# A change to a kernel

A Trainium2 kernel in raw Bass. Each change is traced through the code before it is run; then its result is given, and at the end why.

## The inputs

From the reference program:

~~~python
kernel_name = 'mk_cond_seq_d2_seqx_r8_a44a9b'
~~~

The reference program's inputs, by name, type and shape:

~~~text
x: float32 [16, 128, 128]
cond_1024: float32 [16, 128]
mask_BxS_bk1: bool [16, 128]
L0_cond_norm1_w: float32 [128]
L0_cond_film1_w: float32 [128, 256]
L0_cond_film1_b: float32 [256]
L0_cond_q_w: float32 [128, 128]
L0_cond_q_b: float32 [128]
L0_cond_k_w: float32 [128, 128]
L0_cond_k_b: float32 [128]
L0_cond_v_w: float32 [128, 128]
L0_cond_v_b: float32 [128]
L0_cond_proj_w: float32 [128, 128]
L0_cond_proj_b: float32 [128]
L0_cond_norm2_w: float32 [128]
L0_cond_film2_w: float32 [128, 256]
L0_cond_film2_b: float32 [256]
L0_cond_mlp_w1: float32 [128, 512]
L0_cond_mlp_b1: float32 [512]
L0_cond_mlp_w2: float32 [512, 128]
L0_cond_mlp_b2: float32 [128]
L1_cond_qkv_w: float32 [384, 128]
L1_cond_qkv_b: float32 [384]
L1_cond_proj_w: float32 [128, 128]
L1_cond_proj_b: float32 [128]
L1_cond_fc1_w: float32 [512, 128]
L1_cond_fc1_b: float32 [512]
L1_cond_fc2_w: float32 [128, 512]
L1_cond_fc2_b: float32 [128]
L1_cond_ada_w: float32 [768, 128]
L1_cond_ada_b: float32 [768]
~~~

## The kernel

This version passes the check below. Parts that the changes do not touch are left out, as marked.

~~~python
from contextlib import ExitStack
import concourse.bass as bass
from concourse import mybir
F32 = mybir.dt.float32
F32R = mybir.dt.float32r
BF16 = mybir.dt.bfloat16
I32 = mybir.dt.int32
ALU = mybir.AluOpType
ACT = mybir.ActivationFunctionType
AX = mybir.AxisListType
B, N, C = 16, 128, 128
H, HD = 16, 8
F = 4 * C
FC = F // C
G = 4
# ... lines 16 to 18 left out
MROW = 12
# ... lines 20 to 33 left out
def build(nc, x, weights, rows, mask, mask_t, gates, out):
    with ExitStack() as ctx:
        def sb(name, shape, dt=F32):
            return ctx.enter_context(nc.sbuf_tensor(name, shape, dt))
        def sem(name):
            return ctx.enter_context(nc.semaphore(name))
        W = sb("W", [128, W_ALL])
        R = sb("R", [128, R_ALL])
        xs = sb("xs", [N, B, C])
        xb = sb("xb", [N, B, C])
# ... lines 44 to 52 left out
        ident = sb("ident", [128, 128])
        identb = sb("identb", [128, 128], BF16)
        xn = [sb(f"xn{u}", [N, G, C]) for u in range(2)]
# ... lines 56 to 65 stand in the diff
        arden = sb("arden", [N, 2, G])
        wvp = sb("wvp", [C, C])
# ... lines 68 to 76 left out
        gate = sb("gate", [N, B, 2, C])
        pbias1 = sb("pbias1", [N, C])
        bcol1 = sb("bcol1", [C, N])
        gtmp = sb("gtmp", [N, G, C])
        mask_i = sb("mask_i", [128, B, N], I32)
        maskt_i = sb("maskt_i", [N, B], I32)
        valid = sb("valid", [N, B])
        mod32 = sb("mod32", [128, 32])
        sel_f = sb("sel_f", [128, 4])
        row_amp = sb("row_amp", [128, 1])
# ... lines 87 to 93 stand in the diff
        qbv = [sb(f"qbv{u}", [N, C]) for u in range(2)]
        qk = [sb(f"qk{u}", [N, 2, H, HD]) for u in range(2)]
# ... lines 96 to 107 stand in the diff
        onT = [sb(f"onT{u}", [C, N]) for u in range(2)]
        attn = [sb(f"attn{u}", [N, C]) for u in range(2)]
        ps = ctx.enter_context(nc.psum_tensor("ps", [128, 8, 512], F32))
        def bank(i):
            return ps[:, i, :].rearrange("p (g n) -> p g n", g=G)
# ... lines 113 to 115 left out
        def row(name, size=C, at=0):
# ... lines 117 to 120 left out
        COL = {"q_b": 0, "k_b": 1, "v_b": 2, "n1": 3, "n2": 4, "film1": 5, "film2": 7, "mlp_b1": 9}
        COL1 = {"ada": 0, "v_b": 6, "fc1": 7}
# ... lines 123 to 132 stand in the diff
        PER_GROUP = 2 * G + 2
        def stats_end(k, g):
            return PER_GROUP * (G * k + g + 1)
        def settled(eng):
            eng.sem_inc(s["settled"], 1)
        def batch(t, b):
            return t[:, bass.ds(b, 1), :].rearrange("p a c -> p (a c)")
        block = ctx.enter_context(nc.Block())
        @block.sync
        def _(sp):
            sp.dma_start(xs[:, 0:G], x[:, 0:G]).then_inc(s["x_in0"], 16)
            for n, (a, b) in enumerate((("q", "x_end"), ("ada", "qkv"), ("mlp1", "m_end"), ("qkv", None))):
                a, b = W_AT[a], W_AT[b] if b else W_ALL
                sp.dma_start(W[:, a:b], weights[:, a:b]).then_inc(s[("w_attn0", "w_ada", "w_mlp0", "w_block1")[n]], 16)
                if n == 0:
                    for g in range(1, 4):
                        sp.dma_start(xs[:, G * g:G * g + G], x[:, G * g:G * g + G]).then_inc(s[f"x_in{g}"], 16)
# ... lines 150 to 152 left out
            sp.dma_start(gate[:], gates.rearrange("b f -> (b f)").partition_broadcast(128)).then_inc(s["gate_in"], 16)
# ... lines 154 to 158 left out
        def _(pe):
            mm = nc.tensor.matmul
            def transposes(dst, src, signal):
                for j in range(G):
                    ins = nc.tensor.transpose(dst[:, j], src[:, j], ident[:])
# ... lines 164 to 167 left out
            def a_qkv(g):
# ... lines 169 to 173 left out
                for j in range(G):
                    ins = mm(bank(3)[:, j], hT[u][:, j], wvp[:], start=True, stop=True, skip_group_check=True)
                ins.then_inc(s["a_V"], 1)
            def a_scores(g):
# ... lines 178 to 180 left out
                for j in range(G):
                    ins = mm(bank(4 + 3 * u)[:, j], qT[u][:, j], kT[u][:, j], start=True, stop=True, skip_group_check=True)
# ... lines 183 to 187 left out
            def a_weighted(g):
# ... lines 189 to 191 left out
                for j in range(G):
                    ins = mm(bank(6)[:, j], pT0[g % 2][:, j], v0[g % 2][:, j], start=True, stop=True, skip_group_check=True)
                ins.then_inc(s["a_PV"], 1)
            def m_norm(p, g, t_bank):
                pe.wait_ge(s[p + "xn"], g + 1)
                if g:
                    pe.wait_ge(s[p + "h"], g)
                transposes(bank(t_bank), xn[g % 2], s[p + "T"])
            def m_up(p, g, w1, h_bank, chunks=range(FC)):
                for f in chunks:
# ... lines 202 to 205 left out
                    mm(ps[:, h_bank + f, :], w(w1, C, C * f), hT[g % 2][:], start=True, stop=True).then_inc(s[p + "M1"], 1)
            def m_down(p, g, w2, o_bank):
# ... lines 208 to 210 left out
                for j in range(G):
                    for f in range(FC):
                        ins = mm(bank(o_bank)[:, j], hid[g % 2][:, f, j], w(w2, C, C * f),
                                 start=(f == 0), stop=(f == FC - 1), skip_group_check=True)
                ins.then_inc(s[p + "M2"], 1)
            def front_a(b, u):
                pe.wait_ge(s["c_xc"], b + 1)
                nc.tensor.transpose(ps[:, 6, 0:N], xc[u][:], ident[:]).then_inc(s["c_Tx"], 1)
            def front_b(b, u):
                pe.wait_ge(s["c_h"], b + 1)
                mm(ps[:, 4, 0:2 * C], hc[u][:], w("qkv", 2 * C), start=True, stop=True).then_inc(s["c_QK"], 1)
                mm(ps[:, 7, 0:C], hc[u][:], w("qkv", C, 2 * C), start=True, stop=True).then_inc(s["c_V"], 1)
            def split_rows(u, n, t):
                return qkx[u][:, n].rearrange("n (t r) s d -> n t (r s d)", t=4)[:, t]
            def front_q(b, u):
                pe.wait_ge(s["c_lo"], 2 * b + 1)
                for t in range(4):
                    ins = nc.tensor.transpose(bank(6)[:, t], split_rows(u, 0, t), ident[:])
# ... lines 229 to 274 stand in the diff
                    pe.wait_ge(s["c_v"], b + 1)
                    if not isinstance(b, int) or b:
# ... lines 277 to 286 stand in the diff
                pe.wait_ge(s["c_oT"], b + 1)
                for e in range(2):
                    ins = nc.tensor.transpose(ps[:, 5, 128 * e:128 * e + 128], oT[u][:, e], ident[:])
                ins.then_inc(s["c_T2"], 1)
            def back_b(b, u):
                pe.wait_ge(s["c_on"], b + 1)
                nc.tensor.transpose(ps[:, 4, 0:N], on[u][:].rearrange("n h d -> n (h d)"), ident[:]).then_inc(s["c_T3"], 1)
# ... lines 294 to 324 stand in the diff
                ins = mm(ps[:, 7, B * j:B * j + B], w(("film1", "film2")[j // 2], C, C * (j % 2)), w("cond", B),
                         start=(j == 0), stop=True, skip_group_check=True)
            ins.then_inc(s["film_mm"], 1)
# ... lines 328 to 330 left out
            mm(ps[:, 6, 0:C], w("vt"), w("proj"), start=True, stop=True).then_inc(s["wvp_mm"], 1)
            pe.wait_ge(s["bcol_ok"], 1)
            mm(ps[:, 5, 0:C], bcol[:], w("proj"), start=True, stop=True).then_inc(s["wvp_mm"], 1)
# ... lines 334 to 349 left out
            m_norm("b_", 1, 0)
# ... lines 351 to 353 left out
            pe.wait_ge(s["w_ada"], 16)
            pe.wait_ge(s["silu_ok"], 1)
# ... lines 356 to 361 stand in the diff
                         skip_group_check=True)
            ins.then_inc(s["gate_mm"], 1)
# ... lines 364 to 367 left out
            mm(ps[:, 6, 0:C], bcol1[:], w("proj1"), start=True, stop=True).then_inc(s["bias_mm"], 1)
            m_norm("b_", 2, 0)
            m_down("b_", 0, "mlp2", 5)
            m_up("b_", 2, "mlp1", 1)
            m_norm("b_", 3, 0)
# ... lines 373 to 377 left out
            front_a(0, 0)
            pe.wait_ge(s["b_gelu"], 4 * FC)
            front_b(0, 0)
# ... lines 381 to 395 stand in the diff
            m_norm("d_", 1, 6)
            back_a(B - 1, 1)
            m_up("d_", 0, "fc1", 0, range(2))
            back_b(B - 1, 1)
            m_up("d_", 0, "fc1", 0, range(2, 4))
            back_c(B - 1, 1)
            m_up("d_", 1, "fc1", 0)
            m_norm("d_", 2, 6)
            m_down("d_", 0, "fc2", 7)
# ... lines 405 to 411 left out
        def _(act):
            a = nc.scalar.activation
            act.dma_start(W[:, 0:W_AT["q"]], weights[:, 0:W_AT["q"]]).then_inc(s["w_film"], 16)
            act.dma_start(R[:, :], rows.partition_broadcast(128)).then_inc(s["rows_in"], 16)
            act.dma_start(mask_i[:], mask.rearrange("b n -> (b n)").partition_broadcast(128)).then_inc(s["mask_in"], 16)
            act.dma_start(maskt_i[:], mask_t).then_inc(s["mask_in"], 16)
            act.wait_ge(s["w_film"], 16)
            a(cond_e[:], w("cond", B), ACT.Exp, scale=-1.0).then_inc(s["silu_e"], 1)
            def affine(p, g, k, src):
                act.wait_ge(s[p + "T"], g + 1)
                for j in range(G):
                    b = G * g + j
                    ins = a(hT[g % 2][:, j], src[:, j], ACT.Identity, bias=shift[:, k, b:b + 1],
# ... lines 425 to 463 left out
            def front_h(b, u):
                act.wait_ge(s["c_Tx"], b + 1)
                act.wait_ge(s["ada_ok"], 1)
                a(hc[u][:], ps[:, 6, 0:N], ACT.Identity, bias=shift[:, 2, bass.ds(b, 1)],
                  scale=scale[:, 2, bass.ds(b, 1)]).then_inc(s["c_h"], 1)
            def front_v(b, u):
                act.wait_ge(s["c_V"], b + 1)
                v = ps[:, 7, 0:C].rearrange("n (a k d) -> n a k d", k=2, d=HD)
                slots = vx[u][:].rearrange("n (a z) -> n a z", z=64)
                for k in range(2):
                    ins = a(slots[:, :, 48 * k:48 * k + HD], v[:, :, k], ACT.Copy)
                ins.then_inc(s["c_v"], 1)
            def front_hi(b, u):
                for n, (ready, slots, signal) in enumerate((("c_q", slice(0, 2), "c_hiq"), ("c_k", slice(0, 4, 2), "c_hik"))):
                    act.wait_ge(s[ready], b + 1)
                    a(qkx[u][:, n, :, slots].bitcast(F32R), qk[u][:, n].unsqueeze(2).broadcast_to((N, H, 2, HD)),
                      ACT.Copy).then_inc(s[signal], 1)
# ... lines 481 to 486 stand in the diff
                    a(pT[u][:, 2 * e:2 * e + 2], ps[:, 2 * e:2 * e + 2, :].rearrange("n r (t q) -> n r t q", t=4),
                      ACT.Exp, scale=HD ** -0.5).then_inc(s["c_exp"], 1)
# ... lines 489 to 517 stand in the diff
            gelus("d_", 0, ACT.Gelu_apprx_tanh, "cols1", COL1["fc1"], 0)
            gelus("d_", 1, ACT.Gelu_apprx_tanh, "cols1", COL1["fc1"], 0)
            affine("d_", 2, 3, bank(6))
            gelus("d_", 2, ACT.Gelu_apprx_tanh, "cols1", COL1["fc1"], 0)
            affine("d_", 3, 3, bank(6))
            gelus("d_", 3, ACT.Gelu_apprx_tanh, "cols1", COL1["fc1"], 0)
        @block.vector
        def _(dve):
            v = nc.vector
            v.memset(half[:], -0.5).then_inc(s["half_ok"], 1)
            def statistics(k, g):
                ok = s["stats_ok"]
                base = stats_end(k, g) - PER_GROUP
                if base:
                    dve.wait_ge(ok, base)
                for j in range(G):
                    v.bn_stats(bn[:, j], xs[:, G * g + j]).then_inc(ok, 1)
                for j in range(G):
                    dve.wait_ge(ok, base + j + 1)
                    v.bn_aggr(agg[:, j], bn[:, j]).then_inc(ok, 1)
                ve = var_eps[:, k, G * g:G * g + G]
                dve.wait_ge(ok, base + 2 * G)
# ... lines 540 to 547 left out
            def m_norm(p, k, g):
                dve.wait_ge(s[p + "pow"], g + 1)
                if g > 1:
                    dve.wait_ge(s[p + "T"], g - 1)
                for j in range(G):
                    b = G * g + j
                    if k == 1:
                        ins = v.tensor_scalar(xn[g % 2][:, j], xs[:, b], rstd[:, 1, b:b + 1], None, ALU.mult)
                    else:
                        ins = v.tensor_scalar(xn[g % 2][:, j], xs[:, b], mean[:, 1, b:b + 1], rstd[:, 3, b:b + 1],
                                              ALU.subtract, ALU.mult)
                ins.then_inc(s[p + "xn"], 1)
# ... lines 560 to 626 left out
            def b_residual(g):
# ... lines 628 to 630 left out
                v.tensor_tensor(xs[:, b:b + G], bank(5), xb[:, b:b + G], ALU.add).then_inc(s["b_res"], 1)
                dve.wait_ge(s["b_res"], g + 1)
                statistics(2, g)
            def d_residual(g):
# ... lines 635 to 638 left out
                v.tensor_tensor(gmul[g % 2][:], bank(7), gate[:, b:b + G, 1, :], ALU.mult).then_inc(s["d_gm"], 1)
                dve.wait_ge(s["d_gm"], g + 1)
                dve.wait_ge(s["d_xb"], g + 1)
                v.tensor_tensor(xs[:, b:b + G], gmul[g % 2][:], xb[:, b:b + G], ALU.add).then_inc(s["d_res"], 1)
            dve.wait_ge(s["a_res"], 12)
            statistics(1, 2)
# ... lines 645 to 651 stand in the diff
                                      1.0 if n < 2 else 0.0, ALU.add, ALU.add)
            ins.then_inc(s["ada_ok"], 1)
            dve.wait_ge(s["gate_mm"], 1)
# ... lines 655 to 662 stand in the diff
            v.tensor_scalar(row_amp[:], mod32[:, MROW:MROW + 1], -MASKED, None, ALU.mult)
            v.tensor_scalar(row_neg[:], mod32[:, MROW:MROW + 1], MASKED, None, ALU.mult).then_inc(s["selc_ok"], 1)
            dve.wait_ge(s["bias_mm"], 1)
            v.tensor_tensor(pbias1[:], ps[:, 6, 0:C], row("proj1_b"), ALU.add).then_inc(s["pbias_ok"], 1)
            b_residual(0)
            m_norm("b_", 1, 3)
            b_residual(1)
            b_residual(2)
            def front_x(b, u):
                if not isinstance(b, int) or b >= 2:
                    dve.wait_ge(s["c_Tx"], b - 1)
                settled(dve)
                v.tensor_scalar(xc[u][:], batch(xs, b), mean[:, 0, bass.ds(b, 1)], rstd[:, 2, bass.ds(b, 1)],
                                ALU.subtract, ALU.mult).then_inc(s["c_xc"], 1)
            def front_qk(b, u):
                dve.wait_ge(s["c_QK"], b + 1)
                dve.wait_ge(s["c_qbv"], b + 1)
                settled(dve)
                v.scalar_tensor_tensor(out=qk[u][:, 0].rearrange("n h d -> n (h d)"), in0=ps[:, 4, 0:C],
                                       scalar=valid[:, bass.ds(b, 1)], in1=qbv[u][:], op0=ALU.mult, op1=ALU.add)\
                    .then_inc(s["c_q"], 1)
                v.tensor_tensor(qk[u][:, 1].rearrange("n h d -> n (h d)"), ps[:, 4, C:2 * C], row("qk_b", C, C), ALU.add)\
                    .then_inc(s["c_k"], 1)
# ... lines 686 to 699 stand in the diff
                dve.wait_ge(s["c_nm"], 4 * b + 1)
                settled(dve)
                v.scalar_tensor_tensor(out=rest, in0=m, scalar=valid[:, bass.ds(b, 1)], in1=nm[u][:, :, 0:4],
                                       op0=ALU.mult, op1=ALU.subtract).then_inc(s["c_nm"], 1)
                dve.wait_ge(s["c_nm"], 4 * b + 2)
                v.tensor_copy(nm[u][:, :, 4:8], rest).then_inc(s["c_nm"], 1)
                dve.wait_ge(s["c_nm"], 4 * b + 3)
# ... lines 707 to 713 stand in the diff
                v.reciprocal(rden[u][:], o[:, :, HD]).then_inc(s["c_rden"], 1)
                dve.wait_ge(s["c_rden"], b + 1)
                v.tensor_tensor(on[u][:], o[:, :, 0:HD], rden[u][:].unsqueeze(2).broadcast_to((N, 16, HD)), ALU.mult)\
                    .then_inc(s["c_on"], 1)
            def turned_o(b, u):
                dve.wait_ge(s["c_T3"], b + 1)
                v.tensor_copy(onT[u][:], ps[:, 4, 0:N]).then_inc(s["c_onT"], 1)
            def gated(b, u):
                dve.wait_ge(s["c_pr"], b + 1)
                dve.wait_ge(s["gate_in"], 16)
                settled(dve)
                v.tensor_tensor(attn[u][:], ps[:, 5, 0:C], gate[:, bass.ds(b, 1), 0, :].rearrange("p a c -> p (a c)"),
                                ALU.mult).then_inc(s["c_at"], 1)
            def next_statistics(b):
                dve.wait_ge(s["c_res"], b + 1)
                settled(dve)
                v.bn_stats(bn_c[:], batch(xs, b)).then_inc(s["c_st"], 1)
                dve.wait_ge(s["c_st"], 4 * b + 1)
                settled(dve)
                v.bn_aggr(agg_c[:], bn_c[:]).then_inc(s["c_st"], 1)
                dve.wait_ge(s["c_st"], 4 * b + 2)
# ... lines 735 to 774 stand in the diff
            m_norm("d_", 3, 2)
            next_statistics(B - 1)
            d_residual(0)
            m_norm("d_", 3, 3)
# ... lines 779 to 782 left out
        def _(pool):
            p = nc.gpsimd
            for m in (ident, identb):
                p.memset(m[:], 0.0).then_inc(s["ident_ok"], 1)
            pool.wait_ge(s["ident_ok"], 2)
# ... lines 788 to 793 stand in the diff
                else:
                    pool.wait_ge(s["c_st"], 4 * G * (g + 1))
# ... lines 796 to 798 left out
            def bias_add(g, bias, signal):
                b = G * g
                p.tensor_tensor(xb[:, b:b + G], xs[:, b:b + G], bias.unsqueeze(1).broadcast_to((N, G, C)), ALU.add)\
                    .then_inc(signal, 1)
            def a_norm(g):
# ... lines 804 to 807 left out
                for j in range(G):
                    b = G * g + j
                    ins = p.tensor_scalar(xn[g % 2][:, j], xs[:, b], rstd[:, 0, b:b + 1], 0.0, ALU.mult, ALU.add)
                ins.then_inc(s["a_xn"], 1)
# ... lines 812 to 814 left out
            p.tensor_scalar(bcol[:], ident[:], 0.0, col("cols0", COL["v_b"]), ALU.mult, ALU.add).then_inc(s["bcol_ok"], 1)
# ... lines 816 to 825 left out
            p.tensor_scalar(bcol1[:], ident[:], 0.0, col("cols1", COL1["v_b"]), ALU.mult, ALU.add).then_inc(s["bcol_ok"], 1)
# ... lines 827 to 830 left out
                pool.wait_ge(s["a_res"], G * (g + 1))
                bias_add(g, row("mlp_b2"), s["b_xb"])
            for u in range(2):
                p.memset(vx[u][:], 0.0).then_inc(s["c_vinit"], 1)
                p.memset(nm[u][:], 0.0).then_inc(s["c_vinit"], 1)
            pool.wait_ge(s["c_vinit"], 4)
            for u in range(2):
# ... lines 838 to 863 stand in the diff
                    pool.wait_ge(s[signal], b + 1)
                    p.tensor_tensor(qkx[u][:, n, :, lo].bitcast(F32R), qk[u][:, n].unsqueeze(2).broadcast_to((N, H, 2, HD)),
                                    qkx[u][:, n, :, hi], ALU.subtract).then_inc(s["c_lo"], 1)
            def residual(b, u):
                pool.wait_ge(s["c_at"], b + 1)
# ... lines 869 to 879 stand in the diff
            pool.wait_ge(s["gate_in"], 16)
# ... lines 881 to 897 stand in the diff
                                ALU.mult).then_inc(s["d_gp"], 1)
                pool.wait_ge(s["d_gp"], g + 1)
                p.tensor_tensor(xb[:, b:b + G], xs[:, b:b + G], gtmp[:], ALU.add).then_inc(s["d_xb"], 1)
                pool.wait_ge(s["d_xb"], g + 1)
# ... lines 902 to 908 stand in the diff
            root(3, 3, s["d_pow"])
            for g in range(1, 4):
                d_bias(g)
def kernel(**inputs):
    import numpy as np
    import concourse.bacc as bacc
    from concourse.bass_utils import run_bass_kernel_spmd
    a = {k: np.asarray(v) for k, v in inputs.items()}
    l0 = {k[8:]: v for k, v in a.items() if k.startswith("L0_cond_")}
    l1 = {k[8:]: v for k, v in a.items() if k.startswith("L1_cond_")}
# ... lines 919 to 926 stand in the diff
                         l0["film2_b"], l0["mlp_b1"]),
# ... lines 928 to 936 stand in the diff
    in_map = {
        "x": np.ascontiguousarray(a["x"].transpose(1, 0, 2)),
        "weights": np.ascontiguousarray(np.concatenate([packed[n] for n, size in _W if size], axis=1)),
        "rows": np.concatenate([l0["proj_b"], l0["mlp_b2"], l1["qkv_b"][:2 * C], l1["proj_b"], l1["fc2_b"],
                                ada_b[2], ada_b[5]]),
        "mask": a["mask_BxS_bk1"].astype(np.int32),
        "mask_t": np.ascontiguousarray(a["mask_BxS_bk1"].T).astype(np.int32),
# ... lines 944 to 951 left out
~~~

## The check

Each version is built for the chip and then run in the instruction-level simulator with its race detector on. The run must end, and the outputs must be finite and agree with the reference within bounds. A version can fail by a data race, a semaphore race, a deadlock, NaN or inf, wrong values, a read of memory that it has not written, or a refusal by the build. The simulator fills memory that was never written with NaN and refuses most reads of bytes that still belong to an earlier tile.

## Change 1, to the kernel above

~~~diff
--- before.py
+++ after.py
@@ -56,10 +56,8 @@
         hT = [sb(f"hT{u}", [C, G, N]) for u in range(2)]
         scale = sb("scale", [C, 4, B])
         shift = sb("shift", [C, 4, B])
-        qT = [sb(f"qT{u}", [C, G, N]) for u in range(2)]
-        kT = [sb(f"kT{u}", [C, G, N]) for u in range(2)]
-        v0 = [sb(f"av{u}", [N, G, C]) for u in range(2)]
-        p0 = [sb(f"ap{u}", [N, G, N]) for u in range(2)]
+        shared = sb("shared", [128, 8, G, N])
+        qT, kT, v0, p0 = ([shared[:, 2 * n + u] for u in range(2)] for n in range(4))
         pT0 = [sb(f"apT{u}", [N, G, N]) for u in range(2)]
         amax = sb("amax", [N, 2, G])
         aden = sb("aden", [N, 2, G])
@@ -87,7 +85,12 @@
         row_neg = sb("row_neg", [128, 1])
         mask_term = sb("mask_term", [128, B, N], BF16)
         sel_base = sb("sel_base", [128, 4, N], BF16)
-        pick_mask = sb("pick_mask", [128, N], BF16)
+        upto = sb("upto", [128, 128])
+        mask_b = sb("mask_b", [128, B, N], BF16)
+        first = sb("first", [N, B])
+        nofirst = [sb(f"nofirst{u}", [N, N]) for u in range(2)]
+        keep = [sb(f"keep{u}", [N, N]) for u in range(2)]
+        turn_k = [sb(f"turn_k{u}", [N, N], F32R) for u in range(2)]
         sel = [sb(f"sel{u}", [128, 4, N], BF16) for u in range(2)]
         xc = [sb(f"xc{u}", [N, C]) for u in range(2)]
         hc = [sb(f"hc{u}", [C, N]) for u in range(2)]
@@ -96,12 +99,14 @@
         qkx = [sb(f"qkx{u}", [N, 2, H, 4, HD]) for u in range(2)]
         qxT = [sb(f"qxT{u}", [128, 4, N], F32R) for u in range(2)]
         kxT = [sb(f"kxT{u}", [128, 4, N], F32R) for u in range(2)]
+        qdiag = [sb(f"qdiag{u}", [128, 4, 4, N], F32R) for u in range(2)]
+        kdiag = [sb(f"kdiag{u}", [128, 4, 4, N], F32R) for u in range(2)]
         vx = [sb(f"vx{u}", [N, 8 * 64]) for u in range(2)]
         nmax = [sb(f"nmax{u}", [N, 16]) for u in range(2)]
         mrest = [sb(f"mrest{u}", [N, 16]) for u in range(2)]
         nm = [sb(f"nm{u}", [N, 4, 32], BF16) for u in range(2)]
         nmT = [sb(f"nmT{u}", [128, N], BF16) for u in range(2)]
-        pT = [sb(f"pT{u}", [N, 4, 4, N]) for u in range(2)]
+        pT = [shared[:, 4 * u:4 * u + 4] for u in range(2)]
         oT = [sb(f"oT{u}", [128, 2, N]) for u in range(2)]
         rden = [sb(f"rden{u}", [N, 16]) for u in range(2)]
         on = [sb(f"on{u}", [N, 16, HD]) for u in range(2)]
@@ -123,10 +128,10 @@
         names = """settled x_in0 x_in1 x_in2 x_in3 w_film w_attn0 w_ada w_mlp0 w_block1 rows_in mask_in gate_out gate_in y_out
             ident_ok half_ok stats_ok film_mm film_one film_ok silu_e silu_one silu_ok
             ada_mm ada_ok gate_mm gate_ok bias_mm wvp_mm wvp_ok bias_ok bcol_ok pbias_ok
-            valid_ok mod32_ok selc_ok mterm_ok selbase_ok pick_ok c_vinit
+            valid_ok mod32_ok selc_ok mterm_ok selbase_ok upto_ok maskb_ok diag_ok c_first c_keep c_turn c_vinit
             a_pow a_xn a_xb a_T a_h a_Q a_K a_V a_qT a_kT a_v a_S a_max a_exp a_PT a_pT a_PV a_rden a_res
             b_pow b_xn b_xb b_T b_h b_M1 b_gelu b_M2 b_res
-            c_pow c_xb c_gp c_nv c_sel c_qbv c_xc c_Tx c_h c_QK c_V c_q c_k c_v c_hiq c_hik c_lo c_Tq c_Tk c_qT c_kT
+            c_pow c_xb c_gp c_nv c_sel c_qbv c_xc c_Tx c_h c_QK c_V c_q c_k c_v c_hiq c_hik c_lo c_Tq c_Tk c_qT c_kT c_qd c_kd
             c_S c_max c_nm c_NT c_nmT c_ST c_exp c_PV c_oT c_T2 c_rden c_on c_T3 c_onT c_pr c_at c_res c_st
             d_pow d_xn d_xb d_T d_h d_M1 d_gelu d_M2 d_gm d_gp d_res""".split()
         s = {n: sem(n) for n in names}
@@ -229,46 +234,45 @@
                 ins.then_inc(s["c_Tq"], 1)
             def front_k(b, u):
                 pe.wait_ge(s["c_lo"], 2 * b + 2)
+                pe.wait_ge(s["c_turn"], b + 1)
                 pe.wait_ge(s["c_v"], b + 1)
                 for t in range(4):
-                    ins = nc.tensor.transpose(bank(7)[:, t], split_rows(u, 1, t), ident[:])
+                    ins = mm(bank(7)[:, t], split_rows(u, 1, t).bitcast(F32R), turn_k[u][:], start=True, stop=True,
+                             skip_group_check=True)
                 ins.then_inc(s["c_Tk"], 1)
             def rows_of(r):
                 return slice(32 * r, 32 * r + 32)
-            def scores(b, u, e, first):
-                if e == 0:
-                    pe.wait_ge(s["c_sel"], b + 1)
-                if not first:
-                    pe.wait_ge(s["c_exp"], 2 * b + e - 1)
-                for r in (2 * e, 2 * e + 1):
-                    mm(ps[:, r, :], pick_mask[rows_of(r), :], sel[u][rows_of(r)], start=True, stop=False,
-                       skip_group_check=True)
-                if e == 0:
-                    pe.wait_ge(s["c_qT"], b + 1)
-                    pe.wait_ge(s["c_kT"], b + 1)
+            def scores(b, u, back):
+                pe.wait_ge(s["c_qT"], b + 1)
+                pe.wait_ge(s["c_kd"], b + 1)
                 for t in range(4):
-                    for r in (2 * e, 2 * e + 1):
-                        ins = mm(bank(r)[:, t], qxT[u][rows_of(r), t], kxT[u][rows_of(r), t], start=False, stop=True,
+                    if back and t % 2 == 0:
+                        pe.wait_ge(s["c_exp"], 2 * b + t // 2 - 1)
+                    ins = mm(ps[:, t, :], qxT[u][:, t], kdiag[u][:, t], start=True, stop=True)
+                    if t % 2:
+                        ins.then_inc(s["c_S"], 1)
+            def scores_t(b, u):
+                pe.wait_ge(s["c_kT"], b + 1)
+                pe.wait_ge(s["c_qd"], b + 1)
+                for t in range(4):
+                    if t % 2 == 0:
+                        pe.wait_ge(s["c_max"], 2 * b + t // 2 + 1)
+                    mm(ps[:, t, :], kxT[u][:, t], qdiag[u][:, t], start=True, stop=False, skip_group_check=True)
+            def turn_maxima(b, u, front):
+                if front:
+                    pe.wait_ge(s["c_k"], b + 2)
+                pe.wait_ge(s["c_nm"], 4 * b + 4)
+                nc.tensor.transpose(ps[:, 4, 256:256 + N // 2].bitcast(BF16), nm[u][:].rearrange("n r k -> n (r k)"),
+                                    identb[:]).then_inc(s["c_NT"], 1)
+            def subtract_maxima(b, u):
+                pe.wait_ge(s["c_nmT"], b + 1)
+                pe.wait_ge(s["c_sel"], b + 1)
+                for t in range(4):
+                    for r in range(4):
+                        ins = mm(bank(t)[:, r], sel[u][rows_of(r), t], nmT[u][rows_of(r), :], start=False, stop=True,
                                  skip_group_check=True)
-                ins.then_inc(s["c_S"], 1)
-            def scores_t(b, u, e):
-                pe.wait_ge(s["c_max"], 2 * b + e + 1)
-                for t in range(4):
-                    for r in (2 * e, 2 * e + 1):
-                        mm(bank(r)[:, t], kxT[u][rows_of(r), t], qxT[u][rows_of(r), t], start=(t == 0), stop=False,
-                           skip_group_check=True)
-            def turn_maxima(b, u):
-                pe.wait_ge(s["c_nm"], 4 * b + 4)
-                nc.tensor.transpose(ps[:, 6, 0:N // 2].bitcast(BF16), nm[u][:].rearrange("n r k -> n (r k)"),
-                                    identb[:]).then_inc(s["c_NT"], 1)
-            def subtract_maxima(b, u, e):
-                if e == 0:
-                    pe.wait_ge(s["c_nmT"], b + 1)
-                for t in range(4):
-                    for r in (2 * e, 2 * e + 1):
-                        ins = mm(bank(r)[:, t], sel[u][rows_of(r), t], nmT[u][rows_of(r), :], start=False, stop=True,
-                                 skip_group_check=True)
-                ins.then_inc(s["c_ST"], 1)
+                    if t % 2:
+                        ins.then_inc(s["c_ST"], 1)
             def weighted(b, u, e):
                 pe.wait_ge(s["c_exp"], 2 * b + e + 1)
                 if e == 0:
@@ -277,10 +281,11 @@
                         pe.wait_ge(s["c_at"], b)
                     else:
                         pe.wait_ge(s["b_res"], 4)
-                v = vx[u][:].rearrange("n (e t s c) -> n e t s c", e=2, t=4, s=2)
+                v = vx[u][:].rearrange("n (e j s c) -> n e j s c", e=2, j=4, s=2)
+                p = pT[u].rearrange("n (e t) (k s) q -> n e (t k) s q", e=2, k=2)
                 for s2 in range(2):
-                    for t in range(4):
-                        ins = mm(ps[32 * t:32 * t + 32, 5, N * e:N * e + N], v[:, e, t, s2], pT[u][:, 2 * e + s2, t],
+                    for j in range(4):
+                        ins = mm(ps[32 * j:32 * j + 32, 5, N * e:N * e + N], v[:, e, j, s2], p[:, e, j, s2],
                                  start=(s2 == 0), stop=(s2 == 1), skip_group_check=True)
                 ins.then_inc(s["c_PV"], 1)
             def back_a(b, u):
@@ -294,31 +299,28 @@
             def back_c(b, u):
                 pe.wait_ge(s["c_onT"], b + 1)
                 mm(ps[:, 5, 0:C], onT[u][:], w("proj1"), start=True, stop=True).then_inc(s["c_pr"], 1)
-            def step(b, u, first=False, last=False):
-                scores(b, u, 0, first)
-                scores(b, u, 1, first)
-                if not last:
-                    front_a(b + 1, 1 - u)
-                if not first:
+            def step(b, u, back=True, front=True, ahead=True):
+                scores(b, u, back)
+                if front:
+                    front_b(b + 1, 1 - u)
+                if back:
                     weighted(b - 1, 1 - u, 0)
                     weighted(b - 1, 1 - u, 1)
-                if not last:
-                    front_b(b + 1, 1 - u)
-                scores_t(b, u, 0)
-                turn_maxima(b, u)
-                scores_t(b, u, 1)
-                subtract_maxima(b, u, 0)
-                subtract_maxima(b, u, 1)
-                if not first:
+                scores_t(b, u)
+                if back:
                     back_a(b - 1, 1 - u)
-                if not last:
+                if front:
                     front_q(b + 1, 1 - u)
-                    pe.wait_ge(s["c_k"], b + 2)
-                if not first:
+                turn_maxima(b, u, front)
+                subtract_maxima(b, u)
+                if back:
                     back_b(b - 1, 1 - u)
-                if not last:
+                if front:
                     front_k(b + 1, 1 - u)
-                if not first:
+                if ahead:
+                    pe.wait_ge(s["c_qT"], b + 2)
+                    front_a(b + 2, u)
+                if back:
                     back_c(b - 1, 1 - u)
             pe.wait_ge(s["w_film"], 16)
             for j in range(4):
@@ -356,6 +358,9 @@
             for n, j in enumerate((1, 4, 0, 3)):
                 ins = mm(ps[:, 6, B * n:B * n + B], w("ada", C, C * j), silu[:], start=(n == 0), stop=True,
                          skip_group_check=True)
+            pe.wait_ge(s["upto_ok"], 2)
+            pe.wait_ge(s["valid_ok"], 1)
+            ins = mm(ps[:, 6, 4 * B:5 * B], upto[:], valid[:], start=False, stop=True, skip_group_check=True)
             ins.then_inc(s["ada_mm"], 1)
             for n, j in enumerate((2, 5)):
                 ins = mm(ps[0:B, 7, C * n:C * n + C], silu[:], w("ada", C, C * j), start=(n == 0), stop=True,
@@ -381,15 +386,16 @@
             m_down("b_", 3, "mlp2", 5)
             front_q(0, 0)
             front_k(0, 0)
-            pe.wait_ge(s["pick_ok"], 1)
+            pe.wait_ge(s["c_qT"], 1)
+            front_a(1, 1)
             pe.wait_ge(s["c_vinit"], 8)
-            step(0, 0, first=True)
+            step(0, 0, back=False)
             step(1, 1)
             with pe.Fori(0, B // 2 - 2) as i:
                 step(2 * i + 2, 0)
                 step(2 * i + 3, 1)
-            step(B - 2, 0)
-            step(B - 1, 1, last=True)
+            step(B - 2, 0, ahead=False)
+            step(B - 1, 1, front=False, ahead=False)
             m_norm("d_", 0, 6)
             weighted(B - 1, 1, 0)
             weighted(B - 1, 1, 1)
@@ -481,6 +487,12 @@
             def front_q(b, u):
                 act.wait_ge(s["c_Tq"], b + 1)
                 a(qxT[u][:], bank(6), ACT.Copy).then_inc(s["c_qT"], 1)
+            def front_qdiag(b, u):
+                act.wait_ge(s["c_qT"], b + 1)
+                for r in range(4):
+                    rows = slice(32 * r, 32 * r + 32)
+                    ins = a(qdiag[u][rows, :, r], qxT[u][rows], ACT.Copy)
+                ins.then_inc(s["c_qd"], 1)
             def weights_of(b, u):
                 for e in range(2):
                     act.wait_ge(s["c_ST"], 2 * b + e + 1)
@@ -489,29 +501,34 @@
             def back_o(b, u):
                 act.wait_ge(s["c_PV"], 2 * b + 2)
                 a(oT[u][:], ps[:, 5, 0:2 * N].rearrange("p (e n) -> p e n", e=2), ACT.Copy).then_inc(s["c_oT"], 1)
-            def step(b, u, first=False, last=False):
-                if not last:
-                    front_h(b + 1, 1 - u)
-                if not first:
-                    back_o(b - 1, 1 - u)
-                if not last:
+            def step(b, u, back=True, front=True, ahead=True):
+                if front:
                     front_v(b + 1, 1 - u)
                     front_hi(b + 1, 1 - u)
+                if back:
+                    back_o(b - 1, 1 - u)
+                if front:
+                    front_q(b + 1, 1 - u)
                 weights_of(b, u)
-                if not last:
-                    front_q(b + 1, 1 - u)
+                if front:
+                    front_qdiag(b + 1, 1 - u)
+                if ahead:
+                    front_h(b + 2, u)
             front_h(0, 0)
             act.wait_ge(s["c_vinit"], 4)
             front_v(0, 0)
             front_hi(0, 0)
             front_q(0, 0)
-            step(0, 0, first=True)
+            act.wait_ge(s["diag_ok"], 4)
+            front_qdiag(0, 0)
+            front_h(1, 1)
+            step(0, 0, back=False)
             step(1, 1)
             with act.Fori(0, B // 2 - 2) as i:
                 step(2 * i + 2, 0)
                 step(2 * i + 3, 1)
-            step(B - 2, 0)
-            step(B - 1, 1, last=True)
+            step(B - 2, 0, ahead=False)
+            step(B - 1, 1, front=False, ahead=False)
             affine("d_", 0, 3, bank(6))
             back_o(B - 1, 1)
             affine("d_", 1, 3, bank(6))
@@ -645,7 +662,12 @@
             m_norm("b_", 1, 2)
             dve.wait_ge(s["a_res"], 16)
             statistics(1, 3)
+            dve.wait_ge(s["mask_in"], 32)
+            v.tensor_copy(valid[:], maskt_i[:]).then_inc(s["valid_ok"], 1)
+            dve.wait_ge(s["valid_ok"], 1)
             dve.wait_ge(s["ada_mm"], 1)
+            v.scalar_tensor_tensor(out=first[:], in0=ps[:, 6, 4 * B:5 * B], scalar=1.0, in1=valid[:], op0=ALU.is_equal,
+                                   op1=ALU.mult)
             for n, j in enumerate((1, 4, 0, 3)):
                 dst = scale[:, 2 + n, :] if n < 2 else shift[:, n, :]
                 ins = v.tensor_scalar(dst, ps[:, 6, B * n:B * n + B], col("cols1", COL1["ada"] + j),
@@ -655,8 +677,6 @@
             v.tensor_tensor(gate_rows[:].rearrange("b g c -> b (g c)"), ps[0:B, 7, 0:2 * C], row("gate_b", 2 * C)[0:B, :],
                             ALU.add).then_inc(s["gate_ok"], 1)
             dve.wait_ge(s["ident_ok"], 4)
-            dve.wait_ge(s["mask_in"], 32)
-            v.tensor_copy(valid[:], maskt_i[:]).then_inc(s["valid_ok"], 1)
             v.tensor_reduce(mod32[:], ident[:].rearrange("p (r k) -> p k r", r=4), AX.X, ALU.add).then_inc(s["mod32_ok"], 1)
             dve.wait_ge(s["mod32_ok"], 1)
             v.tensor_reduce(sel_f[:], mod32[:, 0:12].rearrange("p (k t) -> p t k", t=4), AX.X, ALU.add)
@@ -686,14 +706,19 @@
             def front_k(b, u):
                 dve.wait_ge(s["c_Tk"], b + 1)
                 v.tensor_copy(kxT[u][:], bank(7)).then_inc(s["c_kT"], 1)
+                dve.wait_ge(s["c_kT"], b + 1)
+                for r in range(4):
+                    rows = slice(32 * r, 32 * r + 32)
+                    ins = v.tensor_copy(kdiag[u][rows, :, r], kxT[u][rows])
+                ins.then_inc(s["c_kd"], 1)
             def maxima(b, u, e):
                 dve.wait_ge(s["c_S"], 2 * b + e + 1)
                 v.tensor_reduce(nmax[u][:, 8 * e:8 * e + 8],
-                                ps[:, 2 * e:2 * e + 2, :].rearrange("n r (t k) -> n (r t) k", t=4), AX.X, ALU.max,
+                                ps[:, 2 * e:2 * e + 2, :].rearrange("n t (r k) -> n (t r) k", r=4), AX.X, ALU.max,
                                 negate=True).then_inc(s["c_max"], 1)
             def split_max(b, u):
-                m = nmax[u][:].rearrange("n (r t) -> n r t", r=4)
-                rest = mrest[u][:].rearrange("n (r t) -> n r t", r=4)
+                m = nmax[u][:].rearrange("n (t r) -> n r t", r=4)
+                rest = mrest[u][:].rearrange("n (t r) -> n r t", r=4)
                 dve.wait_ge(s["c_max"], 2 * b + 2)
                 settled(dve)
                 v.tensor_scalar(nm[u][:, :, 0:4], m, valid[:, bass.ds(b, 1)], None, ALU.mult).then_inc(s["c_nm"], 1)
@@ -707,7 +732,7 @@
                 v.tensor_tensor(nm[u][:, :, 8:12], rest, nm[u][:, :, 4:8], ALU.subtract).then_inc(s["c_nm"], 1)
             def turned_max(b, u):
                 dve.wait_ge(s["c_NT"], b + 1)
-                v.tensor_copy(nmT[u][:], ps[:, 6, 0:N // 2].bitcast(BF16)).then_inc(s["c_nmT"], 1)
+                v.tensor_copy(nmT[u][:], ps[:, 4, 256:256 + N // 2].bitcast(BF16)).then_inc(s["c_nmT"], 1)
             def normalise(b, u):
                 o = ps[:, 5, 0:256].rearrange("n (h z) -> n h z", z=16)
                 dve.wait_ge(s["c_T2"], b + 1)
@@ -735,40 +760,43 @@
                 settled(dve)
                 v.tensor_copy(mean[:, 1, bass.ds(b, 1)], agg_c[:, 0:1]).then_inc(s["c_st"], 1)
                 v.tensor_scalar(var_eps[:, 3, bass.ds(b, 1)], agg_c[:, 1:2], EPS, None, ALU.add).then_inc(s["c_st"], 1)
-            def step(b, u, first=False, last=False, second=False):
-                if not last:
-                    front_x(b + 1, 1 - u)
+            def step(b, u, back=True, front=True, ahead=True, stats=True):
                 maxima(b, u, 0)
+                if front:
+                    front_qk(b + 1, 1 - u)
                 maxima(b, u, 1)
                 split_max(b, u)
-                if not last:
-                    front_qk(b + 1, 1 - u)
                 turned_max(b, u)
-                if not first and not second:
+                if back:
+                    normalise(b - 1, 1 - u)
+                if ahead:
+                    front_x(b + 2, u)
+                if back:
+                    turned_o(b - 1, 1 - u)
+                if front:
+                    front_k(b + 1, 1 - u)
+                if back:
+                    gated(b - 1, 1 - u)
+                if stats:
                     next_statistics(b - 2)
-                if not first:
-                    normalise(b - 1, 1 - u)
-                    turned_o(b - 1, 1 - u)
-                if not last:
-                    front_k(b + 1, 1 - u)
-                if not first:
-                    gated(b - 1, 1 - u)
             dve.wait_ge(s["c_pow"], 1)
             front_x(0, 0)
             front_qk(0, 0)
             b_residual(3)
+            dve.wait_ge(s["diag_ok"], 4)
             front_k(0, 0)
+            front_x(1, 1)
             dve.wait_ge(s["c_pow"], 4)
-            step(0, 0, first=True)
-            step(1, 1, second=True)
+            step(0, 0, back=False, stats=False)
+            step(1, 1, stats=False)
             with dve.Fori(0, B // 2 - 2) as i:
                 step(2 * i + 2, 0)
                 step(2 * i + 3, 1)
-            step(B - 2, 0)
-            step(B - 1, 1, last=True)
+            step(B - 2, 0, ahead=False)
+            step(B - 1, 1, front=False, ahead=False)
             m_norm("d_", 3, 0)
+            m_norm("d_", 3, 1)
             next_statistics(B - 2)
-            m_norm("d_", 3, 1)
             normalise(B - 1, 1)
             turned_o(B - 1, 1)
             gated(B - 1, 1)
@@ -788,6 +816,10 @@
             for m in (ident, identb):
                 p.affine_select(out=m[:], in_=m[:], compare_op=ALU.not_equal, fill=1.0, base=0,
                                 pattern=[[-1, 128]], channel_multiplier=1).then_inc(s["ident_ok"], 1)
+            p.memset(upto[:], 1.0).then_inc(s["upto_ok"], 1)
+            pool.wait_ge(s["upto_ok"], 1)
+            p.affine_select(out=upto[:], in_=upto[:], compare_op=ALU.is_ge, fill=0.0, base=0,
+                            pattern=[[1, 128]], channel_multiplier=-1).then_inc(s["upto_ok"], 1)
             def root(k, g, signal):
                 if k < 3:
                     pool.wait_ge(s["stats_ok"], stats_end(k, g))
@@ -838,26 +870,40 @@
                 for k in range(2):
                     z = vx[u][:].rearrange("n (a z) -> n a z", z=64)[:, :, 48 * k + HD:48 * k + HD + 1]
                     p.memset(z, 1.0).then_inc(s["c_vinit"], 1)
+            for m in qdiag + kdiag:
+                p.memset(m[:].bitcast(F32), 0.0).then_inc(s["diag_ok"], 1)
+            pool.wait_ge(s["mask_in"], 32)
+            p.tensor_scalar(mask_b[:].rearrange("p b n -> p (b n)"), mask_i[:].rearrange("p b n -> p (b n)"), 1.0, 0.0,
+                            ALU.mult, ALU.add).then_inc(s["maskb_ok"], 1)
             pool.wait_ge(s["selc_ok"], 1)
             p.tensor_scalar(mask_term[:].rearrange("p b n -> p (b n)"), mask_i[:].rearrange("p b n -> p (b n)"),
                             row_amp[:, 0:1], row_neg[:, 0:1], ALU.mult, ALU.add).then_inc(s["mterm_ok"], 1)
             root(2, 0, s["c_pow"])
             p.tensor_copy(sel_base[:], sel_f[:].unsqueeze(2).broadcast_to((128, 4, N))).then_inc(s["selbase_ok"], 1)
-            p.tensor_copy(pick_mask[:], mod32[:, MROW:MROW + 1].broadcast_to((128, N))).then_inc(s["pick_ok"], 1)
             def prepare(b, u):
-                if not isinstance(b, int) or b >= 2:
-                    pool.wait_ge(s["c_ST"], 2 * b - 2)
                 settled(pool)
                 p.tensor_tensor(qbv[u][:], row("qk_b"), valid[:, bass.ds(b, 1)].broadcast_to((N, C)), ALU.mult)\
                     .then_inc(s["c_qbv"], 1)
+                one = first[:, bass.ds(b, 1)].broadcast_to((N, N))
+                p.tensor_tensor(nofirst[u][:], ident[:], one, ALU.subtract).then_inc(s["c_first"], 1)
+                p.tensor_tensor(gtmp[:, u], gate[:, bass.ds(b, 1), 0, :].rearrange("p a c -> p (a c)"), pbias1[:], ALU.mult)\
+                    .then_inc(s["c_gp"], 1)
+                pool.wait_ge(s["c_first"], b + 1)
+                settled(pool)
+                p.tensor_tensor(keep[u][:], nofirst[u][:], mask_b[:, bass.ds(b, 1), :].rearrange("p a n -> p (a n)"),
+                                ALU.mult).then_inc(s["c_keep"], 1)
+                pool.wait_ge(s["c_gp"], b + 1)
+                settled(pool)
+                p.tensor_tensor(batch(xb, b), batch(xs, b), gtmp[:, u], ALU.add).then_inc(s["c_xb"], 1)
+                pool.wait_ge(s["c_keep"], b + 1)
+                settled(pool)
+                p.tensor_tensor(turn_k[u][:], keep[u][:], one, ALU.add).then_inc(s["c_turn"], 1)
+                if not isinstance(b, int) or b >= 2:
+                    pool.wait_ge(s["c_ST"], 2 * b - 2)
+                    settled(pool)
                 p.tensor_tensor(sel[u][:], sel_base[:], mask_term[:, bass.ds(b, 1), :].broadcast_to((128, 4, N)), ALU.add)\
                     .then_inc(s["c_sel"], 1)
                 p.tensor_copy(nm[u][:, :, MROW], valid[:, bass.ds(b, 1)].broadcast_to((N, 4))).then_inc(s["c_nv"], 1)
-                p.tensor_tensor(gtmp[:, u], gate[:, bass.ds(b, 1), 0, :].rearrange("p a c -> p (a c)"), pbias1[:], ALU.mult)\
-                    .then_inc(s["c_gp"], 1)
-                pool.wait_ge(s["c_gp"], b + 1)
-                settled(pool)
-                p.tensor_tensor(batch(xb, b), batch(xs, b), gtmp[:, u], ALU.add).then_inc(s["c_xb"], 1)
             def lower(b, u):
                 for n, (hi, lo, signal) in enumerate(((slice(0, 2), slice(2, 4), "c_hiq"),
                                                       (slice(0, 4, 2), slice(1, 4, 2), "c_hik"))):
@@ -869,11 +915,12 @@
                 pool.wait_ge(s["c_xb"], b + 1)
                 settled(pool)
                 p.tensor_tensor(batch(xs, b), attn[u][:], batch(xb, b), ALU.add).then_inc(s["c_res"], 1)
-            def step(b, u, first=False, last=False):
-                if not last:
-                    prepare(b + 1, 1 - u)
+            def step(b, u, back=True, front=True, ahead=True):
+                if front:
                     lower(b + 1, 1 - u)
-                if not first:
+                if ahead:
+                    prepare(b + 2, u)
+                if back:
                     residual(b - 1, 1 - u)
             pool.wait_ge(s["mterm_ok"], 1)
             pool.wait_ge(s["selbase_ok"], 1)
@@ -881,17 +928,19 @@
             pool.wait_ge(s["pbias_ok"], 1)
             pool.wait_ge(s["valid_ok"], 1)
             pool.wait_ge(s["c_vinit"], 8)
+            pool.wait_ge(s["maskb_ok"], 1)
             prepare(0, 0)
             root(2, 1, s["c_pow"])
+            prepare(1, 1)
             lower(0, 0)
             root(2, 2, s["c_pow"])
             root(2, 3, s["c_pow"])
-            step(0, 0, first=True)
+            step(0, 0, back=False)
             step(1, 1)
             with pool.Fori(0, B // 2 - 2) as i:
                 step(2 * i + 2, 0)
                 step(2 * i + 3, 1)
-            step(B - 2, 0)
+            step(B - 2, 0, ahead=False)
             def d_bias(g):
                 b = G * g
                 p.tensor_tensor(gtmp[:], gate[:, b:b + G, 1, :], row("fc2_b").unsqueeze(1).broadcast_to((N, G, C)),
@@ -902,7 +951,7 @@
             root(3, 0, s["d_pow"])
             root(3, 1, s["d_pow"])
             root(3, 2, s["d_pow"])
-            step(B - 1, 1, last=True)
+            step(B - 1, 1, front=False, ahead=False)
             residual(B - 1, 1)
             pool.wait_ge(s["c_res"], B)
             d_bias(0)
@@ -919,8 +968,6 @@
     def columns(*vectors):
         cols = np.concatenate([v.reshape(-1, 128) for v in vectors]).T
         return np.concatenate([cols, np.zeros((128, 16 - cols.shape[1]), np.float32)], axis=1)
-    order = np.arange(C).reshape(4, 2, 2, HD).transpose(1, 0, 2, 3).reshape(-1)
-    qkv = l1["qkv_w"].T
     packed = {
         "cond": a["cond_1024"].T, "film1": l0["film1_w"], "film2": l0["film2_w"],
         "cols0": columns(l0["q_b"], l0["k_b"], l0["v_b"], l0["norm1_w"], l0["norm2_w"], l0["film1_b"],
@@ -928,9 +975,9 @@
         "q": l0["q_w"], "k": l0["k_w"], "vt": l0["v_w"].T, "proj": l0["proj_w"], "mlp1": l0["mlp_w1"],
         "mlp2": l0["mlp_w2"].reshape(FC, 128, C).transpose(1, 0, 2).reshape(128, F),
         "ada": l1["ada_w"].T,
-        "cols1": columns(l1["ada_b"], l1["qkv_b"][2 * C:][order], l1["fc1_b"]),
-        "qkv": np.concatenate([qkv[:, :2 * C], qkv[:, 2 * C:][:, order]], axis=1),
-        "proj1": l1["proj_w"].T[order], "fc1": l1["fc1_w"].T,
+        "cols1": columns(l1["ada_b"], l1["qkv_b"][2 * C:], l1["fc1_b"]),
+        "qkv": l1["qkv_w"].T,
+        "proj1": l1["proj_w"].T, "fc1": l1["fc1_w"].T,
         "fc2": l1["fc2_w"].T.reshape(FC, 128, C).transpose(1, 0, 2).reshape(128, F),
     }
     ada_b = l1["ada_b"].reshape(6, C)
~~~

### Trace

1. Hunks in diff order.
 - Buffers: `qT,kT,v0,p0` and later `pT` become views of `shared`. Added are `upto`, `mask_b`, `first`, `nofirst`, `keep`, `turn_k`, `qdiag`, `kdiag`. `pick_mask` goes.
 - Semaphores: `upto_ok maskb_ok diag_ok c_first c_keep c_turn c_qd c_kd` in, `pick_ok` out.
 - PE: `front_k` becomes a matmul with `turn_k` into bank 7. Scores go to bank t through `kdiag`/`qdiag`. The maxima transpose moves from bank 6 to bank 4, columns 256 up. `weighted` is re-indexed. `step` is reordered and `front_a` runs two batches ahead.
 - PE setup: a matmul of `upto` and `valid` into bank 6, columns 64:80.
 - ACT: `front_qdiag`, and a new `step` order.
 - DVE: `valid` earlier, `first`, `kdiag` copies, maxima layout, a new `step` order.
 - Pool: `upto`, the diag memsets, `mask_b`, a longer `prepare`, a new `step` order.
 - Host: the `order` permutation is removed.

2. Views. `pT[u] = shared[:, 4*u:4*u+4]` is [128,4,4,128]. `rearrange("n (e t) (k s) q -> n e (t k) s q")` merges t (stride 512) with k (stride 256, count 2), and 512 = 2*256, so the merge is legal. pT[0] covers the bytes of qT and kT, and pT[1] those of v0 and p0. ACT writes pT after `c_ST`, which PE increments after its layer-0 reads of them in its own queue. Closed as far as printed. The space total cannot be formed because several declarations are left out. Growth is 512+4096+64+3072+32768 = 40512 bytes, less 16384 and 256.

3. Head order. Score bank t, column block r is head 4t+r. In `p[:, e, j, s2]` e = t//2, j = 2(t%2)+r//2 and s2 = r%2, so head = 8e+2j+s2. In `vx`, slot a = 4e+j with k = s2 holds head 2a+k, the same head. Transposed back, column 128e+32j+16s2+d equals 16*head+d. The order is natural, and dropping `order` on the host agrees with it.

4. `first`. `upto[p, j]` is 1 where j-p >= 0, so `upto.T @ valid` counts valid tokens up to n. `is_equal 1.0` times `valid` marks the first valid one. The matmul is `start=False` in bank 6, whose bits n=0 cleared with `start=True`. The PSUM rules then overwrite columns 64:80, so this is not an accumulation onto stale data. DVE makes `valid` before its wait on `ada_mm`, so PE's wait on `valid_ok` makes no cycle. `first` has no increment of its own, but pool waits on `pbias_ok`, which DVE increments several instructions later.

5. `turn_k`. `(ident - first) * mask + first` gives an identity column for a valid key and the first-valid column for a masked one. `keep` waits for `c_first`, `turn_k` waits for `c_keep`, and PE waits for `c_turn` at b+1. Rewrite of `turn_k[u]` for b+2 in pool's `step(b)`: `lower(b+1)` comes first and waits for `c_hiq` b+2. ACT's `front_hi(b+1)` follows `front_v(b+1)`, which waits for `c_V` b+2, after PE's `front_k(b)`. Closed.

6. Diagonals. `qdiag` and `kdiag` are zeroed by four memsets, and ACT and DVE wait for `diag_ok` 4 before writing the blocks. `scores` waits for `c_kd` b+1, and `scores_t` for `c_qd` b+1. The moving operand is block diagonal, and the product has 512 columns into one bank. Counts: `c_S`, `c_ST`, `c_max` and `c_exp` stay at two per batch. For b=2, `c_exp` is awaited at 3 (t=0) and 4 (t=2), the two exps of batch 1. Closed.

7. Bank 4. The transpose into columns 256:320 follows a wait on `c_k` b+2, so DVE has read Q and K. `subtract_maxima` waits for `c_nmT`, so the next write to bank 4 follows DVE's read of it. Bank 6: `front_a(b+2)` follows `c_qT` b+2, and `front_q(b+1)` follows `front_b(b+1)`, which waited for `c_h`. Bank 7: `front_b(b+1)` follows `c_kd` b+1, which follows DVE's read for b. All three close.

8. `subtract_maxima` now writes `bank(t)[:, r]` from `rows_of(r)`, so four row tiles write one bank back to back. Before, each bank took a single row tile. The Trainium skill's PSUM page says two TensorE writes from different row tiles of one tiling mode into one bank and quadrant raise a collision. Whether the simulator reports this is not shown, so it stays open as a chip hazard.

9. `vx` under the new `step` order. It has two buffers. ACT writes one in `front_v(b, u)`: `act.wait_ge(s["c_V"], b + 1)`, then two copies into `vx[u]`. PE reads it in `weighted(b, u, e)`. Question: does anything put the read for batch b-1 before the write for batch b+1, which has the same u?
 PE `step(b)` is now `scores(b)`; `front_b(b+1)`, ending in `.then_inc(s["c_V"], 1)`; then `weighted(b-1, 1-u, 0)` and `weighted(b-1, 1-u, 1)`.
 ACT `step(b)` is now `front_v(b+1, 1-u)`, `front_hi`, then `back_o(b-1)`, which carries the wait on `c_PV`.

10. By hand, b = 1, u = 1. ACT has finished `step(0)`, so `c_exp` is 2. PE runs `scores(1)` and `front_b(2, 0)`, and `c_V` goes to 3. ACT's `front_v(2, 0)` waits for `c_V >= 3`, passes and writes `vx[0]`. PE meanwhile issues `weighted(0, 0, 0)`. Its waits are `c_exp` >= 1 and `c_v` >= 1, both already met, plus `b_res` 4. It reads `vx[0]` for batch 0, so read and write are on two engines. ACT's earlier waits are `c_ST` for batch 0 and `c_Tx`, all incremented before PE's `weighted(0)`. The first ACT wait that implies the read is `c_PV` >= 2 in `back_o(0)`, and it comes after `front_v(2)`. The wait on `c_v` inside `weighted` is a lower bound, which does not hold the write back.

11. Middle trip b = 6, u = 0: `front_v(7, 1)` waits for `c_V >= 8`, incremented by `front_b(7)` ahead of `weighted(5, 1, ...)`, which reads `vx[1]`. The same hole. The last such trip is b = 14, where `front_v(15, 1)` meets `weighted(13, 1)`. At b = 15 `front=False`, so there is no write. In the old order PE ran `weighted(b-1)` before `front_b(b+1)`, and ACT ran `back_o(b-1)` before `front_v(b+1)`, so either ordering covered it. Both were removed together. The suspicion holds.

12. Remaining double buffers. `pT[u]`: exp of b+1 writes the buffer of b-1 after `c_ST` for b+1, past `weighted(b-1)` on PE. `oT`: `back_o(b-1)` rewrites the buffer of b-3, which PE read before incrementing `c_T2` in an earlier step. `hc[u]`: `front_h(b+2)` follows `c_Tx` b+3, incremented after `front_b(b)`. Deadlock: pool `prepare(b+2)` waits for `c_ST` 2b+2, which PE reaches from `c_sel` b+1, made earlier. No cycle.

13. Ranking. The unordered pair on `vx` (ACT write in `front_v(b+1)`, PE read in `weighted(b-1)`) is certain on every schedule, because no semaphore path joins them, and it is first met at b = 1. Stale or mixed V values would be finite and come only later, at the output comparison. The row-tile writes of step 8 are a second hazard, of uncertain detection. The forecast is a data race.

Verdict before the run: it fails with a data race (chance of passing: 5 in 100).

### Result

The version failed with a data race.

~~~text
PsumBankConflict: PSUM bank conflict (core 0): PE WRITE(ps) and the earlier PE WRITE(ps) both use PSUM bank 0, partitions 0-31, and nothing orders them: the earlier instruction is PE instruction #226 and engine PE is only synchronized with PE instructions through #225. PSUM collision: two Tensor Engine matmuls from different row tiles (stationary operands at SBUF partitions 0 and 32, tiling mode 32x128) write the same PSUM bank quadrant (partitions 0-127 and 0-127) without ordering. The PE array runs different row tiles of one tiling mode concurrently; on trn2 this is NRT error 1004 (PSUM_COLLISION) at 4 or more fp32 columns per matmul and silently wrong sums at 1-2 columns.
Prior Instruction I-403 :  PE Matmult wait:S[c_sel]>=1 out=[dt.float32@ps_set:[[4096, 128], [1, 128]]] in=[dt.bfloat16@nmT0_set:[[128, 32], [1, 128]], dt.bfloat16@sel0_set:[[512, 32], [1, 128]]] start_tensor_calc=False stop_tensor_calc=True tile_size=(32, 128) tile_position=(0, 0) 
Current Instruction I-404 :  PE Matmult out=[dt.float32@ps_set+128:[[4096, 128], [1, 128]]] in=[dt.bfloat16@nmT0_set+4096:[[128, 32], [1, 128]], dt.bfloat16@sel0_set+16384:[[512, 32], [1, 128]]] start_tensor_calc=False stop_tensor_calc=True tile_size=(32, 128) tile_position=(32, 0) 
~~~

## Trying a fix

Step 8's fault: I-403 and I-404 are `subtract_maxima`'s r=0 and r=1 at t=0, row tiles 0 and 32, bank 0. Each row-tile change needs a completion wait; `c_row` supplies it. The `vx` race of steps 9-11 is mended by putting `back_o` before `front_v`.

~~~diff
--- before.py
+++ after.py
@@ -133,5 +133,5 @@
             b_pow b_xn b_xb b_T b_h b_M1 b_gelu b_M2 b_res
             c_pow c_xb c_gp c_nv c_sel c_qbv c_xc c_Tx c_h c_QK c_V c_q c_k c_v c_hiq c_hik c_lo c_Tq c_Tk c_qT c_kT c_qd c_kd
-            c_S c_max c_nm c_NT c_nmT c_ST c_exp c_PV c_oT c_T2 c_rden c_on c_T3 c_onT c_pr c_at c_res c_st
+            c_S c_max c_nm c_NT c_nmT c_row c_ST c_exp c_PV c_oT c_T2 c_rden c_on c_T3 c_onT c_pr c_at c_res c_st
             d_pow d_xn d_xb d_T d_h d_M1 d_gelu d_M2 d_gm d_gp d_res""".split()
         s = {n: sem(n) for n in names}
@@ -268,10 +268,14 @@
                 pe.wait_ge(s["c_nmT"], b + 1)
                 pe.wait_ge(s["c_sel"], b + 1)
-                for t in range(4):
-                    for r in range(4):
+                for r in range(4):
+                    if r:
+                        pe.wait_ge(s["c_row"], 3 * b + r)
+                    for t in range(4):
                         ins = mm(bank(t)[:, r], sel[u][rows_of(r), t], nmT[u][rows_of(r), :], start=False, stop=True,
                                  skip_group_check=True)
-                    if t % 2:
-                        ins.then_inc(s["c_ST"], 1)
+                        if r == 3 and t % 2:
+                            ins.then_inc(s["c_ST"], 1)
+                    if r < 3:
+                        ins.then_inc(s["c_row"], 1)
             def weighted(b, u, e):
                 pe.wait_ge(s["c_exp"], 2 * b + e + 1)
@@ -503,10 +507,9 @@
                 a(oT[u][:], ps[:, 5, 0:2 * N].rearrange("p (e n) -> p e n", e=2), ACT.Copy).then_inc(s["c_oT"], 1)
             def step(b, u, back=True, front=True, ahead=True):
+                if back:
+                    back_o(b - 1, 1 - u)
                 if front:
                     front_v(b + 1, 1 - u)
                     front_hi(b + 1, 1 - u)
-                if back:
-                    back_o(b - 1, 1 - u)
-                if front:
                     front_q(b + 1, 1 - u)
                 weights_of(b, u)
~~~

Each row tile now visits four different banks, and the next starts after the previous one's last matmul has completed. `c_row` rises three times per batch, so `3 * b + r` counts correctly; `c_ST` stays at two. `back_o` waits for `c_PV`, which PE reaches after `front_b` without needing the new `front_v`, so no cycle appears. SBUF use is unchanged. The main risk is another fault in the reordered steps, hidden until now. Chance of passing: 80 in 100.

The patched version passed the check.

The run confirms the simulator result only, as the patched version was not run on a chip. The patch cures the fault. It gives up overlap between row tiles, even in different banks, and both `c_ST` increments move to the last pass. "Each row-tile change needs a completion wait" is too strong: only row tiles of one tiling mode that write the same bank and quadrant need a wait or an explicit drain, and a zero-padded full-height operand could take their place. The `back_o` hunk was not tested alone.

## Why change 1 failed

The Trainium skill's PSUM page and the message give the rule: the PE queue does not separate two row tiles of one tiling mode in one bank and quadrant. Before the change, `bank(r)[:, t]` tied each bank to one row tile, so no extra order was needed. A chip would be harmed: at 128 fp32 columns per matmul the page's measurements give error 1004.

The trace in hindsight. The forecast named the right kind of failure but rested on the `vx` pair of steps 9 to 11. The run stopped on the pair that step 8 had described and left open. Step 13 ranks wrongly in "a second hazard, of uncertain detection": the simulator reports this pair, the check counts it as a data race, and it is met in batch 0, before the `vx` pair of b = 1. Step 8 was right about the pair and the rule.

The `vx` fault recounts correctly, but no run failed on it. The patched version does not have it, since `front_v` now follows `back_o`, which waits for `c_PV`.

To carry over. When a change re-maps which PSUM bank small-K matmuls write, list for each bank the start partitions of the stationary operands. Two different row tiles of one tiling mode in one bank and quadrant need ordering beyond the PE queue, or a zero-padded full-height operand in their place.
